# A change to a kernel

A Trainium2 kernel in raw Bass. Each change is traced through the code before it is run; then its result is given, and at the end why.

## The inputs

From the reference program:

~~~python
kernel_name = 'mk_adaln_attn_ffn_d2_seqx_r8_8de148'
~~~

The reference program's inputs, by name, type and shape:

~~~text
x: float32 [16, 128, 128]
cond_1024: float32 [16, 128]
L0_attn_key: float32 [256, 2, 128]
L0_attn_value: float32 [256, 2, 128]
L0_attn_in_proj_weight: float32 [384, 128]
L0_attn_out_weight: float32 [128, 128]
L0_cond2_weight_matrix: float32 [256, 128]
L0_cond2_W_proj: float32 [128, 128]
L0_cond2_b_proj: float32 [128]
L0_ffn_W_fc: float32 [512, 128]
L0_ffn_b_fc: float32 [512]
L0_ffn_A_fc: float32 [16, 128]
L0_ffn_B_fc: float32 [512, 16]
L0_ffn_W_proj: float32 [128, 512]
L0_ffn_b_proj: float32 [128]
L0_ffn_A_proj: float32 [16, 512]
L0_ffn_B_proj: float32 [128, 16]
L1_cond_Wx: float32 [128, 128]
L1_cond_Wh: float32 [128, 128]
L1_cond_b: float32 [128]
L1_attn_w_a: float32 [128, 128]
L1_attn_w_x: float32 [128, 128]
L1_attn_w_out: float32 [128, 64]
L1_attn_mat_v_real: float32 [64, 64]
L1_attn_mat_v_imag: float32 [64, 64]
L1_attn_last_hidden_real: float32 [64]
L1_attn_last_hidden_imag: float32 [64]
L1_cond2_Wxz: float32 [128, 128]
L1_cond2_bxz: float32 [128]
L1_cond2_Whz: float32 [128, 128]
L1_cond2_bhz: float32 [128]
L1_cond2_Wxr: float32 [128, 128]
L1_cond2_bxr: float32 [128]
L1_cond2_Whr: float32 [128, 128]
L1_cond2_bhr: float32 [128]
L1_cond2_Wxh: float32 [128, 128]
L1_cond2_bxh: float32 [128]
L1_cond2_Whh: float32 [128, 128]
L1_cond2_bhh: float32 [128]
L1_cond2_Whq: float32 [128, 128]
L1_cond2_bhq: float32 [128]
L1_ffn_Win: float32 [128, 64]
L1_ffn_bin_: float32 [64]
L1_ffn_W1: float32 [64, 16]
L1_ffn_b1: float32 [64, 16]
L1_ffn_W2: float32 [64, 16]
L1_ffn_b2: float32 [64]
L1_ffn_Wout: float32 [64, 128]
L1_ffn_bout: float32 [128]
~~~

## The kernel

This version passes the check below. Parts that the changes do not touch are left out, as marked.

~~~python
from contextlib import ExitStack
import numpy as np
import concourse.bass as bass
import concourse.mybir as mybir
F32 = mybir.dt.float32
F16 = mybir.dt.float16
BF16 = mybir.dt.bfloat16
I32 = mybir.dt.int32
ACT = mybir.ActivationFunctionType
ALU = mybir.AluOpType
AX = mybir.AxisListType
B, T, D = 16, 128, 128
TOK = B * T
# ... lines 14 to 17 left out
NI = 64
NK = 8
CT = 8
CH = CT * B
NCH = T // CT
TILE = 512
NT = TOK // TILE
HB = B // 2
NEWTON_PER_CHUNK = 3
RSQRT_MAGIC = float(0x5f3759df)
RSQRT_STEPS = 3
QMAX = 127.0
ROUND = 12582912.0
def bc(ap, axis, n):
    v = ap.unsqueeze(axis)
    return v.to_broadcast(list(v.shape[:axis]) + [n] + list(v.shape[axis + 1:]))
def build(nc, d, out):
    with ExitStack() as ctx:
        def sb(name, shape, dt=F32):
            return ctx.enter_context(nc.sbuf_tensor(name, shape, dt))
        def sem(name):
            return ctx.enter_context(nc.semaphore(name))
        psum = ctx.enter_context(nc.psum_tensor("psum", [128, 8, 512], F32))
        bank = [psum[:, i, :] for i in range(8)]
        x_all = sb("x_all", [128, TOK])
        cond = sb("cond", [128, B])
        w_qkv = sb("w_qkv", [128, 3, 128])
        w_o = sb("w_o", [128, 128])
        ident = sb("ident", [128, 128])
        ones = sb("ones", [128, 128])
        kmask = sb("kmask", [128, 8])
        vmask = sb("vmask", [128, 8])
        rep_f = sb("rep_f", [128, CT, 128])
        rep = sb("rep", [128, CT, 128], BF16)
        c2_w = sb("c2_w", [128, 3, 128])
        c2_b = sb("c2_b", [128, 1])
        w_ff = sb("w_ff", [128, 2, F])
        a_ff = sb("a_ff", [R, 128 + F])
# ... lines 56 to 62 stand in the diff
        v_ri = sb("v_ri", [64, 2, 128])
        a_t = sb("a_t", [128, 128])
# ... lines 65 to 71 stand in the diff
        b_in = sb("b_in", [128, 1])
        w1 = sb("w1", [128, NK])
        b1 = sb("b1", [128, NK])
        w2 = sb("w2", [128, NK])
        b2 = sb("b2", [64, 1])
        w_y = sb("w_y", [128, 128])
        b_y = sb("b_y", [128, 1])
# ... lines 79 to 112 left out
        w_eff = sb("w_eff", [128, 2, F])
        u_c2 = sb("u_c2", [128, B])
# ... lines 115 to 120 stand in the diff
        c_lo = sb("c_lo", [128, B], F16)
        r_hi = sb("r_hi", [128, B], F16)
        r_lo = sb("r_lo", [128, B], F16)
        h_rnn = sb("h_rnn", [128, 2, CT, B])
        ax = sb("ax", [128, 2, 2, NI])
        ax2 = sb("ax2", [128, 2, 2, NI])
        mag = sb("mag", [128, 2, NI])
        rsq = sb("rsq", [128, 2, NI])
        rsq_t = sb("rsq_t", [128, 2, NI])
        rsq_u = sb("rsq_u", [128, 2, NI])
        root = sb("root", [128, 2, NI])
        den_a = sb("den_a", [128, NI])
        inv_a = sb("inv_a", [128, NI])
        fac_a = sb("fac_a", [128, NI])
        a4 = sb("a4", [128, NI, 4])
# ... lines 136 to 141 stand in the diff
        vinv_r = sb("vinv_r", [128, 128])
        vinv_i = sb("vinv_i", [128, 128])
        g_out = sb("g_out", [128, 2, 3, 128])
        g_r = sb("g_r", [128, B])
        g_z = sb("g_z", [128, B])
        g_omz = sb("g_omz", [128, B])
        g_zh = sb("g_zh", [128, B])
        g_ht = sb("g_ht", [128, B])
        g_p = sb("g_p", [128, B])
        rh = sb("rh", [128, B])
        rh_hi = sb("rh_hi", [128, B], F16)
        rh_lo = sb("rh_lo", [128, B], F16)
        hg = sb("hg", [128, 2, CT, B])
        hg_hi = sb("hg_hi", [128, B], F16)
        hg_lo = sb("hg_lo", [128, B], F16)
# ... lines 157 to 164 stand in the diff
            sem(n) for n in ("c_prod", "c_sum", "c_max", "c_sub", "c_exp", "c_tot", "c_rec", "c_wts"))
        (w_dve, w_pe, w_act) = (sem(n) for n in ("setup_dve", "setup_pe", "setup_act"))
        (s_qin, s_qkv, s_qpar, s_kbd, s_v1, s_v2, s_vs, s_vrep, s_vbd, s_sc, s_pmax, s_psub, s_exp, s_psum, s_prec,
         s_pt, s_ptb, s_pv, s_att, s_attt, s_attc, s_o, s_res) = (sem(n) for n in (
             "s_qin", "s_qkv", "s_qpar", "s_kbd", "s_v1", "s_v2", "s_vs", "s_vrep", "s_vbd", "s_sc", "s_pmax",
             "s_psub", "s_exp", "s_psum", "s_prec", "s_pt", "s_ptb", "s_pv", "s_att", "s_attt", "s_attc", "s_o",
# ... lines 171 to 178 stand in the diff
             "u_mm", "u_cp", "s_init", "s_m", "s_red", "s_s", "y_mm", "x_1", "v_inv", "v_out"))
# ... lines 180 to 187 stand in the diff
            sp.dma_start(x_all[:, :], d["x"]).then_inc(ld_x, 16)
            sp.dma_start(cond[:, :], d["cond"]).then_inc(ld_x, 16)
            for dst, src in ((w_qkv[:, :, :], "w_qkv"), (w_o[:, :], "w_o"), (ident[:, :], "ident"),
                             (kmask[:, :], "kmask"), (vmask[:, :], "vmask"), (rep_f[:, :, :], "rep")):
                sp.dma_start(dst, d[src]).then_inc(ld_att, 16)
            for dst, src in ((a_t[:, :], "a_t"), (a_n[:, :], "a_n")):
                sp.dma_start(dst, d[src]).then_inc(ld_v, 16)
            for dst, src in ((w_ff[:, :, :], "w_ff"), (a_ff[:, :], "a_ff"), (b_ff[:, :], "b_ff"),
# ... lines 196 to 204 stand in the diff
                sp.dma_start(dst, d[src]).then_inc(ld_l1, 16)
            with sp.Fori(0, NCH // 2) as p:
                sp.wait_ge(q_x, p + 1)
# ... lines 208 to 214 stand in the diff
            pool.memset(q_par[:, :, :, :], 0.0).then_inc(zeros_set, 1)
            pool.memset(pt_par[:, :, :, :], 0.0).then_inc(zeros_set, 1)
            pool.memset(vinv_r[:, :], 0.0).then_inc(zeros_set, 1)
            pool.memset(g_out[:, :, :, :], 0.0).then_inc(zeros_set, 1)
            pool.memset(vinv_i[:, :], 0.0).then_inc(zeros_set, 1)
            pool.memset(s_end[:, :, :], 0.0).then_inc(zeros_set, 1)
            pool.wait_ge(ld_att, ATT_LOADS)
            pool.tensor_copy(rep[:, :, :], rep_f[:, :, :]).then_inc(rep_set, 1)
            pool.wait_ge(ld_rec, 16)
            pool.tensor_copy(w_hi[:, :, :], w_rec[:, :, :]).then_inc(split_w, 1)
# ... lines 225 to 233 stand in the diff
            pe.wait_ge(w_dve, 2)
            pe.matmul(bank[7][:, 0:1], ones[:, :], fro[:, 0:1], start=True, stop=True).then_inc(w_pe, 1)
            for t in range(NT):
# ... lines 237 to 239 left out
                pe.matmul(bank[t % 2][:, :], ones[:, :], prod[:, t, :], start=True, stop=True).then_inc(c_sum, 1)
            pe.wait_ge(ld_att, ATT_LOADS)
            pe.wait_ge(w_dve, 7)
            pe.matmul(bank[6][0:2, 0:128], wmax[:, :], ident[:, :], start=True, stop=True).then_inc(w_pe, 1)
# ... lines 244 to 247 left out
            for k in range(FB):
                mm = pe.matmul(bank[5][:, 128 * k:128 * k + 128], a_ff[:, 128 + 128 * k:256 + 128 * k],
# ... lines 250 to 273 left out
            def attention(c, par, last):
# ... lines 275 to 300 left out
                for h in range(2):
                    mm = pe.transpose(bank[5][:, 128 * h:128 * h + 128], probs[:, 8 * h:8 * h + 8, :], ident[:, :])
# ... lines 303 to 306 left out
                for g in range(4):
                    for h in range(2):
                        for o in range(2):
                            mm = pe.matmul(bank[6][32 * g:32 * g + 32, 64 * h:64 * h + 64],
# ... lines 311 to 329 left out
            for t in range(NT):
# ... lines 331 to 342 left out
                for k in range(FB):
                    pe.wait_ge(f_ge, FB * t + k + 1)
                    mm = pe.matmul(bank[6][:, :], w_eff[:, 1, 128 * k:128 * k + 128], g_ff[:, t % 2, k, :],
                                   start=(k == 0), stop=(k == FB - 1))
                mm.then_inc(f_pr, 1)
# ... lines 348 to 364 stand in the diff
                pe.matmul(ps, w_hi[:, w, :], hi, start=False, stop=False, skip_group_check=True)
                lo_ready()
                pe.matmul(ps, w_lo[:, w, :], lo, start=False, stop=False, skip_group_check=True)
# ... lines 368 to 385 stand in the diff
                        hi, lo = (c_hi, c_lo) if start else (r_hi, r_lo)
# ... lines 387 to 452 stand in the diff
        def _(act):
            for t in range(NT):
                act.wait_ge(c_sub, t + 1)
                act.activation(wts[:, TILE * t:TILE * t + TILE], prod[:, t, :], ACT.Exp,
                               scale=float(D) ** -0.5).then_inc(c_exp, 1)
            act.wait_ge(w_pe, 6)
            act.activation(u_c2[:, :], bank[3][:, 0:B], ACT.Gelu, bias=c2_b[:, 0:1]).then_inc(w_act, 1)
            def newton_ev(n):
                act.wait_ge(n_x, n + 1)
                act.activation(xx[:, :, :], bank[7][:, 128:384], ACT.Copy).then_inc(n_ev, 1)
            def attention(c, par, last):
# ... lines 464 to 468 left out
                for o in range(2):
                    src = bank[5][:, 0:256].rearrange("p (h g o s) -> p h g o s", h=2, g=4, o=2)[:, :, :, o, :]
                    dst = pt_par[:, o, :, :].rearrange("p h (g o s) -> p h g o s", g=4, o=2)[:, :, :, o, :]
# ... lines 472 to 483 left out
            attention(NCH - 1, 1, True)
            for t in range(NT):
                for k in range(FB):
                    act.wait_ge(f_fc, FB * t + k + 1)
                    if t >= 2 and k == 0:
# ... lines 489 to 529 stand in the diff
            dve.wait_ge(ld_v, V_LOADS)
            dve.tensor_tensor(dd[:, :], a_n[:, :], a_n[:, :], ALU.mult).then_inc(w_dve, 1)
            dve.wait_ge(w_dve, 1)
            dve.tensor_reduce(fro[:, 0:1], dd[:, :], AX.X, ALU.add).then_inc(w_dve, 1)
# ... lines 534 to 683 left out
            dve.tensor_copy(vinv_r[0:64, 0:64], xx[0:64, 1, 0:64]).then_inc(v_inv, 1)
            dve.tensor_copy(vinv_r[64:128, 64:128], xx[64:128, 1, 64:128]).then_inc(v_inv, 1)
            dve.tensor_copy(vinv_i[0:64, 0:64], xx[0:64, 1, 64:128]).then_inc(v_inv, 1)
            dve.tensor_scalar(vinv_i[64:128, 64:128], xx[64:128, 1, 0:64], -1.0, None, ALU.mult).then_inc(v_inv, 1)
            dve.wait_ge(ld_l1, L1_LOADS)
            dve.tensor_copy(h0_3[:, 1:3], h0_ri[:, :]).then_inc(h0_set, 1)
            dve.tensor_scalar(h0_3[:, 0:1], h0_ri[:, 1:2], -1.0, None, ALU.mult).then_inc(h0_set, 1)
            dve.wait_ge(o_mm, 1)
            for h in range(2):
                rows = slice(64 * h, 64 * h + 64)
# ... lines 694 to 737 stand in the diff
                dve.wait_ge(a_fac, c1 + 1)
                dve.tensor_tensor(a4[:, :, 0:4:3], bc(ax[:, 0, 0, :], 2, 2), bc(fac_a[:, :], 2, 2), ALU.mult)
# ... lines 740 to 777 stand in the diff
                        dve.tensor_tensor(rh_hi[:, :], g_r[:, :], before, ALU.mult).then_inc(g_rh16, 1)
                        dve.tensor_tensor(rh[:, :], g_r[:, :], before, ALU.mult).then_inc(g_rh, 1)
                        dve.wait_ge(g_rh, n + 1)
                        dve.tensor_tensor(rh_lo[:, :], rh[:, :], rh_hi[:, :], ALU.subtract).then_inc(g_rlo, 1)
                        dve.wait_ge(g_zs, n + 1)
                        dve.tensor_tensor(g_zh[:, :], g_z[:, :], before, ALU.mult).then_inc(g_zhs, 1)
# ... lines 784 to 810 stand in the diff
                        dve.tensor_tensor(g_p[:, :], g_omz[:, :], g_ht[:, :], ALU.mult).then_inc(g_ps, 1)
# ... lines 812 to 852 stand in the diff
    from concourse.bass_utils import run_bass_kernel_spmd
    a = {k: np.asarray(v) for k, v in inputs.items()}
    cat, col = np.concatenate, lambda v: v.reshape(-1, 1)
    v_re, v_im = a["L1_attn_mat_v_real"], a["L1_attn_mat_v_imag"]
    w_a, w_x = (a[n].reshape(NI, 2, D).transpose(2, 1, 0) for n in ("L1_attn_w_a", "L1_attn_w_x"))
# ... lines 858 to 862 left out
    arrays = {
# ... lines 864 to 873 left out
        "w_ff": np.stack([a["L0_ffn_W_fc"].T, a["L0_ffn_W_proj"].T.reshape(FB, 128, D).transpose(1, 0, 2).reshape(128, F)], 1),
        "a_ff": cat([a["L0_ffn_A_fc"], a["L0_ffn_A_proj"]], 1),
        "b_ff": cat([a["L0_ffn_B_fc"].T, a["L0_ffn_B_proj"].T], 1),
        "bias_ff": cat([a["L0_ffn_b_fc"].reshape(FB, 128).T, col(a["L0_ffn_b_proj"])], 1),
        "c2_w": np.stack([a["L0_cond2_W_proj"], a["L0_cond2_weight_matrix"][:D], a["L0_cond2_weight_matrix"][D:]], 1),
# ... lines 879 to 891 stand in the diff
        "b_in": twice(col(a["L1_ffn_bin_"])),
        "w1": pairs(a["L1_ffn_W1"]),
        "b1": pairs(a["L1_ffn_b1"]),
        "w2": pairs(a["L1_ffn_W2"]),
        "b2": col(a["L1_ffn_b2"]),
# ... lines 897 to 907 left out
~~~

## The check

Each version is built for the chip and then run in the instruction-level simulator with its race detector on. The run must end, and the outputs must be finite and agree with the reference within bounds. A version can fail by a data race, a semaphore race, a deadlock, NaN or inf, wrong values, a read of memory that it has not written, or a refusal by the build. The simulator fills memory that was never written with NaN and refuses most reads of bytes that still belong to an earlier tile. The race detector takes semaphore waits and drains, with what follows from them, as order. Queue order serves between TensorE's matmuls and transposes, except in the row-tile case below; on another engine it does not order a compute instruction's write after an earlier compute instruction's read, whatever the distance. It also counts as data races, when nothing orders them, two engines on one PSUM bank and 32-partition quadrant, reads included; two matmuls from different row tiles of one tiling mode into one bank and quadrant; and two Pool instructions in which different Q7 cores both read or both write the same 16 partitions, the cores being counted from each operand's start partition. A wait on an engine's compute instruction covers its earlier compute instructions. Most reads of SBUF or PSUM bytes last written under another tensor's name are refused, padding included.

## Change 1, to the kernel above

~~~diff
--- before.py
+++ after.py
@@ -56,7 +56,6 @@
         b_ff = sb("b_ff", [R, F + 128])
         bias_ff = sb("bias_ff", [128, FB + 1])
         w_rnn = sb("w_rnn", [128, 128])
-        b_rnn = sb("b_rnn", [1, 128])
         w_rec = sb("w_rec", [128, 4, 128])
         w_ax = sb("w_ax", [128, 4, NI])
         w_out2 = sb("w_out2", [128, 128])
@@ -65,7 +64,7 @@
         a_n = sb("a_n", [128, 128])
         h0_ri = sb("h0_ri", [128, 2])
         w_gx = sb("w_gx", [128, 3, 128])
-        b_gx = sb("b_gx", [2, 3, 128])
+        b_in4 = sb("b_in4", [2, 4, 128])
         w_q = sb("w_q", [128, 128])
         b_q = sb("b_q", [128, 1])
         w_in = sb("w_in", [128, 128])
@@ -115,6 +114,9 @@
         u_pr = sb("u_pr", [128, B])
         logits = sb("logits", [128, 2, TILE])
         g_ff = sb("g_ff", [128, 2, FB, TILE])
+        b_s = sb("b_s", [2, 3, 4, 128], BF16)
+        b_r1 = sb("b_r1", [2, 4, 128])
+        ones_b = sb("ones_b", [2, 128], BF16)
         w_hi = sb("w_hi", [128, 4, 128], F16)
         w_lo = sb("w_lo", [128, 4, 128], F16)
         c_hi = sb("c_hi", [128, B], F16)
@@ -136,6 +138,7 @@
         xc = sb("xc", [128, 2, 3, CT + 1, HB])
         h0_3 = sb("h0_3", [128, 3])
         m3 = sb("m3", [128, NI, 2, 3])
+        u_first = sb("u_first", [128, HB, 2])
         s_w = sb("s_w", [128, HB, 2])
         s_end = sb("s_end", [128, HB, 2])
         s_all = sb("s_all", [128, 2, NI])
@@ -157,8 +160,8 @@
         y_g = sb("y_g", [128, 2 * CH])
         s_ff = sb("s_ff", [128, 2 * CH])
         relu = sb("relu", [128, NK, 2 * CH])
-        w2y = sb("w2y", [128, NK, 128])
-        o_bias = sb("o_bias", [128, 1])
+        w2_d = sb("w2_d", [128, NK, 64])
+        g_s = sb("g_s", [64, 2 * CH])
         ld_x, ld_att, ld_ff, ld_v, ld_rec, ld_l1 = (sem(n) for n in ("ld_x", "ld_att", "ld_ff", "ld_v", "ld_rec", "ld_l1"))
         zeros_set, rep_set, q_setup, h0_set, s_div = (sem(n) for n in ("zeros_set", "rep_set", "q_setup", "h0_set", "s_div"))
         (c_prod, c_sum, c_max, c_sub, c_exp, c_tot, c_rec, c_wts) = (
@@ -171,8 +174,8 @@
              "s_res"))
         (n_t, n_d, n_x, n_ev) = (sem(n) for n in ("n_t", "n_d", "n_x", "n_ev"))
         (f_lg, f_lgc, f_fc, f_ge, f_pr, f_x) = (sem(n) for n in ("f_lg", "f_lgc", "f_fc", "f_ge", "f_pr", "f_x"))
-        (split_w, split_c, r_mm, r_h16, r_h, r_low) = (
-            sem(n) for n in ("split_w", "split_c", "r_mm", "r_h16", "r_h", "r_low"))
+        (split_w, split_b, split_c, r_mm, r_h16, r_h, r_low) = (
+            sem(n) for n in ("split_w", "split_b", "split_c", "r_mm", "r_h16", "r_h", "r_low"))
         (a_mm, a_cp, a_sq, a_mag, a_y, a_yy, a_myy, a_den, a_inv, a_root, a_fac, a_a4, a_xc, a_roll, a_xn, u_mm, u_cp, s_init, s_m, s_red, s_s,
          y_mm, x_1, v_inv, v_out) = (sem(n) for n in (
              "a_mm", "a_cp", "a_sq", "a_mag", "a_y", "a_yy", "a_myy", "a_den", "a_inv", "a_root", "a_fac", "a_a4", "a_xc", "a_roll", "a_xn",
@@ -180,8 +183,8 @@
         (g_rmm, g_zmm, g_cmm, g_rs, g_zs, g_oz, g_hs, g_rh16, g_rh, g_rlo, g_zhs, g_ps, g_h16, g_h, g_hlo) = (
             sem(n) for n in ("g_rmm", "g_zmm", "g_cmm", "g_rs", "g_zs", "g_oz", "g_hs", "g_rh16", "g_rh", "g_rlo",
                              "g_zhs", "g_ps", "g_h16", "g_h", "g_hlo"))
-        (y_pe, y_cp, i_mm, i_cp, q_re, q_mm, q_x, w2_set, o_set, o_mm, o_cp, stored) = (sem(n) for n in (
-            "y_pe", "y_cp", "i_mm", "i_cp", "q_re", "q_mm", "q_x", "w2_set", "o_set", "o_mm", "o_cp", "stored"))
+        (y_pe, y_cp, i_mm, i_cp, q_re, q_mm, q_x, w2_set, o_mm, g_mm, g_cp, stored) = (sem(n) for n in (
+            "y_pe", "y_cp", "i_mm", "i_cp", "q_re", "q_mm", "q_x", "w2_set", "o_mm", "g_mm", "g_cp", "stored"))
         block = ctx.enter_context(nc.Block())
         @block.sync
         def _(sp):
@@ -196,9 +199,9 @@
                              (bias_ff[:, :], "bias_ff"), (c2_w[:, :, :], "c2_w"), (c2_b[:, :], "c2_b")):
                 sp.dma_start(dst, d[src]).then_inc(ld_ff, 16)
             sp.dma_start(w_rec[:, :, :], d["w_rec"]).then_inc(ld_rec, 16)
-            for dst, src in ((w_rnn[:, :], "w_rnn"), (b_rnn[:, :], "b_rnn"), (w_ax[:, :, :], "w_ax"),
+            for dst, src in ((w_rnn[:, :], "w_rnn"), (w_ax[:, :, :], "w_ax"),
                              (w_out2[:, :], "w_out2"), (v_ri[:, :, :], "v_ri"), (h0_ri[:, :], "h0_ri"),
-                             (w_gx[:, :, :], "w_gx"), (b_gx[:, :, :], "b_gx"), (w_q[:, :], "w_q"),
+                             (w_gx[:, :, :], "w_gx"), (b_in4[:, :, :], "b_in4"), (w_q[:, :], "w_q"),
                              (b_q[:, :], "b_q"), (w_in[:, :], "w_in"), (b_in[:, :], "b_in"), (w1[:, :], "w1"),
                              (b1[:, :], "b1"), (w2[:, :], "w2"), (b2[:, :], "b2"), (w_y[:, :], "w_y"),
                              (b_y[:, :], "b_y")):
@@ -208,7 +211,7 @@
                 sp.dma_start(out[:, bass.ds(p * 2 * CH, 2 * CH)],
                              x_all[:, bass.ds(p * 2 * CH, 2 * CH)]).then_inc(stored, 16)
             sp.wait_ge(stored, 16 * (NCH // 2))
-        ATT_LOADS, FF_LOADS, V_LOADS, L1_LOADS = 16 * 6, 16 * 6, 16 * 2, 16 * 18
+        ATT_LOADS, FF_LOADS, V_LOADS, L1_LOADS = 16 * 6, 16 * 6, 16 * 2, 16 * 17
         @block.gpsimd
         def _(pool):
             pool.memset(ones[:, :], 1.0).then_inc(zeros_set, 1)
@@ -225,9 +228,26 @@
             pool.wait_ge(split_w, 1)
             pool.tensor_tensor(w_lo[:, :, :], w_rec[:, :, :], w_hi[:, :, :], ALU.subtract).then_inc(split_w, 1)
             pool.wait_ge(ld_l1, L1_LOADS)
-            for k in range(NK):
-                pool.tensor_scalar(w2y[:, k, :], w_y[:, :], w2[:, k:k + 1], None, ALU.mult).then_inc(w2_set, 1)
+            pool.wait_ge(split_w, 2)
+            for i, half in enumerate((slice(0, 64), slice(64, 128))):
+                if i:
+                    pool.wait_ge(w2_set, 1)
+                pool.tensor_tensor(w2_d[half, :, :], bc(ident[half, half], 1, NK), bc(w2[half, :], 2, 64),
+                                   ALU.mult).then_inc(w2_set, 1)
+            pool.wait_ge(w2_set, 2)
+            pool.memset(ones_b[:, :], 1.0).then_inc(split_b, 1)
+            pool.tensor_copy(b_s[:, 0, :, :], b_in4[:, :, :]).then_inc(split_b, 1)
+            pool.wait_ge(split_b, 2)
+            pool.tensor_tensor(b_r1[:, :, :], b_in4[:, :, :], b_s[:, 0, :, :], ALU.subtract).then_inc(split_b, 1)
+            pool.wait_ge(split_b, 3)
+            pool.tensor_copy(b_s[:, 1, :, :], b_r1[:, :, :]).then_inc(split_b, 1)
+            pool.wait_ge(split_b, 4)
+            pool.tensor_tensor(b_s[:, 2, :, :], b_r1[:, :, :], b_s[:, 1, :, :], ALU.subtract).then_inc(split_b, 1)
         ZEROS = 7
+        FFN_AT = ({0: (1,), 1: (2,), 2: (3, 4), 3: (5, 6), 4: (7,)}, {5: (0,)})
+        RELU_AT = ({0: (5,), 1: (6,), 3: (7,)}, {4: (0,), 5: (1, 2), 6: (3, 4)})
+        def gate(w, par):
+            return bank[2 * par + w % 2][:, CH * (w // 2):CH * (w // 2) + CH]
         @block.tensor
         def _(pe):
             pe.wait_ge(zeros_set, ZEROS)
@@ -348,17 +368,26 @@
             pe.wait_ge(ld_l1, L1_LOADS)
             pe.wait_ge(f_x, NT)
             for k in range(2):
-                pe.matmul(bank[7][:, 128 * k:128 * k + 128], v_ri[:, k, :], w_out2[0:64, :],
-                          start=True, stop=True)
-            pe.matmul(bank[7][:, 256:257], w_y[0:64, :], b2[:, :], start=True, stop=True).then_inc(o_mm, 1)
+                mm = pe.matmul(bank[7][:, 128 * k:128 * k + 128], v_ri[:, k, :], w_out2[0:64, :],
+                               start=True, stop=True)
+            mm.then_inc(o_mm, 1)
             pe.wait_ge(split_w, 2)
-            pe.wait_ge(w2_set, NK)
+            pe.wait_ge(split_b, 5)
+            pe.wait_ge(w2_set, 2)
             pe.wait_ge(split_c, 2)
+            pe.wait_ge(v_out, 6)
+            def bias(ps, w, first):
+                for part in range(3):
+                    pe.matmul(ps, b_s[:, part, w, :], ones_b[:, :], start=(first and part == 0), stop=False,
+                              skip_group_check=True)
             def rnn_in(k, par):
-                pe.matmul(bank[5][:, CH * par:CH * par + CH], w_rnn[:, :], x_all[:, bass.ds(k * CH, CH)],
-                          start=True, stop=False, skip_group_check=True)
-                pe.matmul(bank[5][:, CH * par:CH * par + CH], b_rnn[:, :], ones[0:1, :], start=False, stop=False,
+                ps = bank[5][:, CH * par:CH * par + CH]
+                bias(ps, 3, True)
+                pe.matmul(ps, w_rnn[:, :], x_all[:, bass.ds(k * CH, CH)], start=False, stop=False,
                           skip_group_check=True)
+            def gate_x(w, par, c):
+                pe.matmul(gate(w, par), w_gx[:, w, :], x_all[:, bass.ds(c * CH, CH)], start=False,
+                          stop=False, skip_group_check=True)
             def four(ps, w, hi, lo, hi_ready, lo_ready, done):
                 hi_ready()
                 pe.matmul(ps, w_lo[:, w, :], hi, start=False, stop=False, skip_group_check=True)
@@ -368,18 +397,42 @@
                 pe.matmul(ps, w_hi[:, w, :], lo, start=False, stop=True, skip_group_check=True).then_inc(done, 1)
             def nothing():
                 pass
-            def tick(k, par, rnn, scan, gru, y_, ffn, pair):
-                c1, c2, c3 = k - 1, k - 2, k - 3
+            def scan_ax(par, parts):
+                for i in parts:
+                    h, w = i // 4, i % 4
+                    mm = pe.matmul(bank[4][64 * h:64 * h + 64, NI * w:NI * w + NI], w_ax[:, w, :],
+                                   h_rnn[:, par, :, HB * h:HB * h + HB], start=True, stop=True)
+                    if i == 7:
+                        mm.then_inc(a_mm, 1)
+            def scan_y(par, parts):
+                for i in parts:
+                    h, w = i // 3, i % 3
+                    ps = bank[6][:, 0:CH].rearrange("p (t b) -> p t b", b=B)[:, :, HB * h:HB * h + HB]
+                    rhs = s_all[:, w, :] if w < 2 else xc[:, par, 1, 1:CT + 1, :]
+                    mm = pe.matmul(ps, g_out[:, h, w, :], rhs, start=(i == 0), stop=(i == 5),
+                                   skip_group_check=True)
+                    if i == 5:
+                        mm.then_inc(y_mm, 1)
+            def ffn_g(pair, kks):
+                for kk in kks:
+                    pe.wait_ge(q_re, NK * pair + kk + 1)
+                    mm = pe.matmul(bank[7][0:64, 0:2 * CH], w2_d[:, kk, :], relu[:, kk, :],
+                                   start=(kk == 0), stop=(kk == NK - 1))
+                    if kk == NK - 1:
+                        mm.then_inc(g_mm, 1)
+            def tick(k, par, rnn, front, scan, gru, y_, ffn, pair):
+                c1, c2, c3, c4 = k - 1, k - 2, k - 3, k - 4
+                odd = 1 - par
                 for j in range(CT):
                     if gru:
-                        n = CT * c2 + j
-                        start = isinstance(c2, int) and c2 == 0 and j == 0
-                        cols = slice(CH * par + B * j, CH * par + B * j + B)
+                        n = CT * c3 + j
+                        start = isinstance(c3, int) and c3 == 0 and j == 0
+                        cols = slice(B * j, B * j + B)
                         hi, lo = (c_hi, c_lo) if start else (hg_hi, hg_lo)
-                        four(bank[0][:, cols], 1, hi[:, :], lo[:, :],
+                        four(gate(0, odd)[:, cols], 1, hi[:, :], lo[:, :],
                              nothing if start else lambda: pe.wait_ge(g_h16, n),
                              nothing if start else lambda: pe.wait_ge(g_hlo, n), g_rmm)
-                        four(bank[1][:, cols], 2, hi[:, :], lo[:, :], nothing, nothing, g_zmm)
+                        four(gate(1, odd)[:, cols], 2, hi[:, :], lo[:, :], nothing, nothing, g_zmm)
                     if rnn:
                         m = CT * k + j
                         start = isinstance(k, int) and k == 0 and j == 0
@@ -387,66 +440,66 @@
                         four(bank[5][:, CH * par + B * j:CH * par + B * j + B], 0, hi[:, :], lo[:, :],
                              nothing if start else lambda: pe.wait_ge(r_h16, m),
                              nothing if start else lambda: pe.wait_ge(r_low, m), r_mm)
-                    if gru:
-                        four(bank[2 + par][:, cols], 3, rh_hi[:, :], rh_lo[:, :],
-                             lambda: pe.wait_ge(g_rh16, n + 1), lambda: pe.wait_ge(g_rlo, n + 1), g_cmm)
-                    if scan and j == 0:
+                    if front and j == 0:
                         pe.wait_ge(r_h, CT * c1 + CT)
-                        for h in range(2):
-                            for w in range(4):
-                                mm = pe.matmul(bank[4][64 * h:64 * h + 64, NI * w:NI * w + NI], w_ax[:, w, :],
-                                               h_rnn[:, 1 - par, :, HB * h:HB * h + HB], start=True, stop=True)
-                        mm.then_inc(a_mm, 1)
-                    if y_ and j == 1:
-                        pe.wait_ge(g_h, CT * c3 + CT)
-                        half = 1 - par
-                        pe.matmul(bank[6][:, CH * half:CH * half + CH], w_q[:, :], hg[:, half, :, :],
+                        if not (isinstance(c1, int) and c1 == 0):
+                            pe.wait_ge(u_cp, c1)
+                        scan_ax(odd, (0, 1))
+                    if front and j == 1:
+                        scan_ax(odd, (4, 5))
+                    if y_ and j == 2:
+                        pe.wait_ge(g_h, CT * c4 + CT)
+                        pe.matmul(bank[6][:, CH * par:CH * par + CH], w_q[:, :], hg[:, par, :, :],
                                   start=True, stop=True).then_inc(y_pe, 1)
                     if scan and j == 3:
-                        if isinstance(c1, int) and c1 == 0:
-                            pe.wait_ge(v_inv, 4)
+                        bias(gate(0, par), 0, True)
+                        bias(gate(1, par), 1, True)
+                        bias(gate(2, par), 2, False)
+                    if scan and j == 4:
+                        pe.wait_ge(s_s, c2 + 1)
+                        if y_:
+                            pe.wait_ge(y_cp, c4 + 1)
+                        scan_y(par, (0, 1))
+                    if scan and j == 5:
+                        scan_y(par, (4, 5))
+                    if scan and j == 6:
+                        pe.wait_ge(x_1, c2 + 1)
+                        gate_x(0, par, c2)
+                    if front and j == 7:
+                        pe.wait_ge(a_xc, c1 + 1)
+                        pe.wait_ge(a_roll, c1 + 1)
+                        pe.matmul(bank[4][:, 256:384], vinv_r[:, :], xc[:, odd, 1:3, 0:CT, :],
+                                  start=True, stop=False)
+                    if gru:
+                        four(gate(2, odd)[:, cols], 3, rh_hi[:, :], rh_lo[:, :],
+                             lambda: pe.wait_ge(g_rh16, n + 1), lambda: pe.wait_ge(g_rlo, n + 1), g_cmm)
+                    if front and j == 0:
+                        scan_ax(odd, (2, 3))
+                    if front and j == 1:
+                        scan_ax(odd, (6, 7))
+                    if scan and j == 4:
+                        scan_y(par, (2, 3))
+                    if scan and j == 6:
+                        gate_x(1, par, c2)
+                        gate_x(2, par, c2)
+                    if ffn and par == 1 and j == 3:
+                        pe.wait_ge(y_cp, c4 + 1)
+                        if isinstance(pair, int) and pair > 0:
+                            pe.wait_ge(q_x, pair)
+                        pe.matmul(bank[7][:, 256:512], w_in[:, :], y_g[:, :], start=True, stop=True).then_inc(i_mm, 1)
+                    if ffn:
+                        ffn_g(pair, FFN_AT[par].get(j, ()))
+                    if ffn and par == 0 and j == 5:
+                        pe.wait_ge(g_cp, pair + 1)
+                        pe.matmul(bank[7][:, 256:512], w_y[0:64, :], g_s[:, :], start=True, stop=True).then_inc(q_mm, 1)
+                    if front and j == 7:
                         pe.wait_ge(a_xn, c1 + 1)
-                        x_ri = xc[:, 1 - par, 1:3, 0:CT, :]
-                        x_nr = xc[:, 1 - par, 0:2, 0:CT, :]
-                        pe.matmul(bank[4][:, 256:384], vinv_r[:, :], x_ri, start=True, stop=False)
-                        pe.matmul(bank[4][:, 256:384], vinv_i[:, :], x_nr, start=False, stop=True).then_inc(u_mm, 1)
-                    if ffn and par == 0 and j == 2:
-                        pe.wait_ge(y_cp, c3 + 1)
-                        pe.matmul(bank[6][:, 256:512], w_in[:, :], y_g[:, :], start=True, stop=True).then_inc(i_mm, 1)
-                    if ffn and (par == 0 and j >= 4 or par == 1 and j < 4):
-                        kk = j - 4 if par == 0 else j + 4
-                        pe.wait_ge(q_re, NK * pair + kk + 1)
-                        mm = pe.matmul(bank[7][:, 0:2 * CH], w2y[:, kk, :], relu[:, kk, :],
-                                       start=(kk == 0), stop=(kk == NK - 1))
-                        if kk == NK - 1:
-                            mm.then_inc(q_mm, 1)
-                    if scan and j == 6:
-                        pe.wait_ge(s_s, c1 + 1)
-                        if y_:
-                            pe.wait_ge(y_cp, c3 + 1)
-                        if isinstance(c1, int) and c1 == 0:
-                            pe.wait_ge(v_out, 6)
-                        for h in range(2):
-                            ps = bank[6][:, 0:CH].rearrange("p (t b) -> p t b", b=B)[:, :, HB * h:HB * h + HB]
-                            for w in range(3):
-                                rhs = s_all[:, w, :] if w < 2 else xc[:, 1 - par, 1, 1:CT + 1, :]
-                                mm = pe.matmul(ps, g_out[:, h, w, :], rhs, start=(h == 0 and w == 0),
-                                               stop=(h == 1 and w == 2), skip_group_check=True)
-                        mm.then_inc(y_mm, 1)
-                    if j == CT - 1 and rnn is True and not (isinstance(k, int) and k == NCH - 1):
+                        pe.matmul(bank[4][:, 256:384], vinv_i[:, :], xc[:, odd, 0:2, 0:CT, :],
+                                  start=False, stop=True).then_inc(u_mm, 1)
+                    if j == 7 and rnn is True and not (isinstance(k, int) and k == NCH - 1):
                         pe.wait_ge(r_h, CT * k + CT)
-                        rnn_in(k + 1, 1 - par)
-                    if scan and j == CT - 1:
-                        pe.wait_ge(x_1, c1 + 1)
-                        if gru:
-                            pe.wait_ge(g_oz, CT * c2 + CT)
-                        at = slice(CH * (1 - par), CH * (1 - par) + CH)
-                        for w, at_bank in ((0, 0), (1, 1), (2, 3 - par)):
-                            ps = bank[at_bank][:, at]
-                            pe.matmul(ps, w_gx[:, w, :], x_all[:, bass.ds(c1 * CH, CH)], start=True,
-                                      stop=False, skip_group_check=True)
-                            pe.matmul(ps, b_gx[:, w, :], ones[0:2, :], start=False, stop=False,
-                                      skip_group_check=True)
+                        rnn_in(k + 1, odd)
+            pe.wait_ge(v_inv, 4)
             rnn_in(0, 0)
             run_ticks(pe, tick)
         @block.scalar
@@ -489,41 +542,72 @@
                         act.wait_ge(f_pr, t - 1)
                     act.activation(g_ff[:, t % 2, k, :], bank[2 + k][:, :], ACT.Gelu,
                                    bias=bias_ff[:, k:k + 1]).then_inc(f_ge, 1)
-            def tick(k, par, rnn, scan, gru, y_, ffn, pair):
-                c1, c2, c3 = k - 1, k - 2, k - 3
+            act.wait_ge(ld_l1, L1_LOADS)
+            act.wait_ge(h0_set, 2)
+            def square_step(c1, i):
+                act.wait_ge(a_y, (RSQRT_STEPS + 1) * c1 + i + 1)
+                act.activation(rsq_t[:, :, :], rsq[:, :, :], ACT.Square).then_inc(a_yy, 1)
+            def tick(k, par, rnn, front, scan, gru, y_, ffn, pair):
+                c1, c2, c3, c4 = k - 1, k - 2, k - 3, k - 4
+                odd = 1 - par
                 for j in range(CT):
+                    cols = slice(B * j, B * j + B)
                     if gru:
-                        n = CT * c2 + j
-                        cols = slice(CH * par + B * j, CH * par + B * j + B)
+                        n = CT * c3 + j
                         act.wait_ge(g_rmm, n + 1)
-                        act.activation(g_r[:, :], bank[0][:, cols], ACT.Sigmoid).then_inc(g_rs, 1)
+                        act.activation(g_r[:, :], gate(0, odd)[:, cols], ACT.Sigmoid).then_inc(g_rs, 1)
                         act.wait_ge(g_zmm, n + 1)
-                        act.activation(g_z[:, :], bank[1][:, cols], ACT.Sigmoid).then_inc(g_zs, 1)
-                        act.activation(g_omz[:, :], bank[1][:, cols], ACT.Sigmoid,
+                        act.activation(g_z[:, :], gate(1, odd)[:, cols], ACT.Sigmoid).then_inc(g_zs, 1)
+                        act.activation(g_omz[:, :], gate(1, odd)[:, cols], ACT.Sigmoid,
                                        scale=-1.0).then_inc(g_oz, 1)
                     if rnn:
                         m = CT * k + j
                         act.wait_ge(r_mm, m + 1)
                         ps = bank[5][:, CH * par + B * j:CH * par + B * j + B]
+                        act.activation(r_hi[:, :], ps, ACT.Tanh).then_inc(r_h16, 1)
                         act.activation(h_rnn[:, par, j, :], ps, ACT.Tanh).then_inc(r_h, 1)
+                    if ffn and par == 0 and j == 5:
+                        act.wait_ge(g_mm, pair + 1)
+                        act.activation(g_s[:, :], bank[7][0:64, 0:2 * CH], ACT.Identity,
+                                       bias=b2[:, 0:1]).then_inc(g_cp, 1)
+                    if front and j in (4, 5, 6):
+                        square_step(c1, j - 4)
+                    if front and j == 7:
+                        roll = xc[:, odd, :, 0, :]
+                        if isinstance(c1, int) and c1 == 0:
+                            act.activation(roll, h0_3[:, :].unsqueeze(2).to_broadcast([128, 3, HB]),
+                                           ACT.Copy).then_inc(a_roll, 1)
+                        else:
+                            act.activation(roll, xc[:, par, :, CT, :], ACT.Copy).then_inc(a_roll, 1)
+                        act.wait_ge(a_xc, c1 + 1)
+                        act.activation(xc[:, odd, 0, 1:CT + 1, :], xc[:, odd, 2, 1:CT + 1, :], ACT.Copy,
+                                       scale=-1.0).then_inc(a_xn, 1)
                     if gru:
                         act.wait_ge(g_cmm, n + 1)
-                        act.activation(g_ht[:, :], bank[2 + par][:, cols], ACT.Tanh).then_inc(g_hs, 1)
-                    if scan and j == 0:
+                        act.activation(g_ht[:, :], gate(2, odd)[:, cols], ACT.Tanh).then_inc(g_hs, 1)
+                    if front and j == 1:
                         act.wait_ge(a_mm, c1 + 1)
                         act.activation(ax2[:, :, :, :], bank[4][:, 0:256], ACT.Square).then_inc(a_sq, 1)
+                    if front and j == 2:
                         act.activation(ax[:, :, :, :], bank[4][:, 0:256], ACT.Copy).then_inc(a_cp, 1)
-                    if y_ and j == 1:
-                        half = 1 - par
-                        act.wait_ge(y_pe, c3 + 1)
-                        act.activation(y_g[:, CH * half:CH * half + CH], bank[6][:, CH * half:CH * half + CH],
+                    if y_ and j == 2:
+                        act.wait_ge(y_pe, c4 + 1)
+                        act.activation(y_g[:, CH * par:CH * par + CH], bank[6][:, CH * par:CH * par + CH],
                                        ACT.Identity, bias=b_q[:, 0:1]).then_inc(y_cp, 1)
-                    if ffn and (par == 0 and j >= 4 or par == 1 and j < 4):
-                        kk = j - 4 if par == 0 else j + 4
-                        if kk == 0:
-                            act.wait_ge(i_cp, pair + 1)
-                        act.activation(relu[:, kk, :], s_ff[:, :], ACT.Relu, bias=b1[:, kk:kk + 1],
-                                       scale=w1[:, kk:kk + 1]).then_inc(q_re, 1)
+                    if front and j == 7:
+                        act.wait_ge(u_mm, c1 + 1)
+                        u = bank[4][:, 256:384].rearrange("p (c n) -> p n c", c=2)
+                        act.activation(u_first[:, :, :], u[:, 0:HB, :], ACT.Copy)
+                        act.activation(m3[:, 0:NI - HB, :, 2], u[:, HB:NI, :], ACT.Copy).then_inc(u_cp, 1)
+                    if ffn and par == 1 and j == 4:
+                        act.wait_ge(i_mm, pair + 1)
+                        act.activation(s_ff[:, :], bank[7][:, 256:512], ACT.Identity,
+                                       bias=b_in[:, 0:1]).then_inc(i_cp, 1)
+                        act.wait_ge(i_cp, pair + 1)
+                    if ffn:
+                        for kk in RELU_AT[par].get(j, ()):
+                            act.activation(relu[:, kk, :], s_ff[:, :], ACT.Relu, bias=b1[:, kk:kk + 1],
+                                           scale=w1[:, kk:kk + 1]).then_inc(q_re, 1)
             run_ticks(act, tick)
         @block.vector
         def _(dve):
@@ -694,44 +778,33 @@
                 dve.tensor_copy(g_out[rows, h, 0, :], bank[7][rows, 0:128]).then_inc(v_out, 1)
                 dve.tensor_scalar(g_out[rows, h, 1, :], bank[7][rows, 128:256], -1.0, None, ALU.mult).then_inc(v_out, 1)
                 dve.tensor_copy(g_out[rows, h, 2, :], w_out2[rows, :]).then_inc(v_out, 1)
-            dve.tensor_tensor(o_bias[:, :], bank[7][:, 256:257], b_y[:, :], ALU.add).then_inc(o_set, 1)
-            dve.wait_ge(h0_set, 2)
-            dve.wait_ge(o_set, 1)
-            def rsqrt_guess(c1):
+            def magnitude(c1):
                 dve.wait_ge(a_sq, c1 + 1)
                 dve.tensor_tensor(mag[:, :, :], ax2[:, :, 0, :], ax2[:, :, 1, :], ALU.add).then_inc(a_mag, 1)
+            def rsqrt_guess(c1):
                 dve.wait_ge(a_mag, c1 + 1)
                 dve.tensor_scalar(rsq[:, :, :].bitcast(I32), mag[:, :, :].bitcast(I32), -0.5, RSQRT_MAGIC,
                                   ALU.mult, ALU.add).then_inc(a_y, 1)
-            def rsqrt_step(c1, i):
-                n = RSQRT_STEPS * c1 + i
-                dve.wait_ge(a_y, (RSQRT_STEPS + 1) * c1 + i + 1)
-                dve.tensor_tensor(rsq_t[:, :, :], rsq[:, :, :], rsq[:, :, :], ALU.mult).then_inc(a_yy, 1)
-                dve.wait_ge(a_yy, n + 1)
+            def rsqrt_u(c1, i):
+                dve.wait_ge(a_yy, RSQRT_STEPS * c1 + i + 1)
                 dve.scalar_tensor_tensor(rsq_u[:, :, :], rsq_t[:, :, :], -0.5, mag[:, :, :],
                                          ALU.mult, ALU.mult).then_inc(a_myy, 1)
-                dve.wait_ge(a_myy, n + 1)
+            def rsqrt_y(c1, i):
+                dve.wait_ge(a_myy, RSQRT_STEPS * c1 + i + 1)
                 dve.scalar_tensor_tensor(rsq[:, :, :], rsq_u[:, :, :], 1.5, rsq[:, :, :],
                                          ALU.add, ALU.mult).then_inc(a_y, 1)
-            def scan_inputs(c1, par, first):
-                roll = xc[:, par, :, 0, :]
-                if first:
-                    dve.tensor_copy(roll, h0_3[:, :].unsqueeze(2).to_broadcast([128, 3, HB])).then_inc(a_roll, 1)
-                else:
-                    dve.tensor_copy(roll, xc[:, 1 - par, :, CT, :]).then_inc(a_roll, 1)
+            def scan_inputs(c1, par):
                 dve.wait_ge(a_y, (RSQRT_STEPS + 1) * (c1 + 1))
                 dve.tensor_tensor(root[:, :, :], mag[:, :, :], rsq[:, :, :], ALU.mult).then_inc(a_root, 1)
                 dve.wait_ge(a_root, c1 + 1)
                 dve.wait_ge(a_cp, c1 + 1)
                 dve.tensor_tensor(xc[:, par, 1:3, 1:CT + 1, :].rearrange("p c t b -> p c (t b)"), ax[:, 1, :, :],
                                   bc(root[:, 1, :], 1, 2), ALU.mult).then_inc(a_xc, 1)
-                dve.wait_ge(a_xc, c1 + 1)
-                dve.tensor_scalar(xc[:, par, 0, 1:CT + 1, :], xc[:, par, 2, 1:CT + 1, :], -1.0, None,
-                                  ALU.mult).then_inc(a_xn, 1)
-            def gate_factor(c1):
+            def a_inverse(c1):
                 dve.tensor_scalar(den_a[:, :], mag[:, 0, :], 1.0, None, ALU.add).then_inc(a_den, 1)
                 dve.wait_ge(a_den, c1 + 1)
                 dve.reciprocal(inv_a[:, :], den_a[:, :]).then_inc(a_inv, 1)
+            def gate_factor(c1):
                 dve.wait_ge(a_inv, c1 + 1)
                 dve.tensor_tensor(fac_a[:, :], root[:, 0, :], inv_a[:, :], ALU.mult).then_inc(a_fac, 1)
             def a_quads(c1):
@@ -740,38 +813,34 @@
                 dve.tensor_tensor(a4[:, :, 2], ax[:, 0, 1, :], fac_a[:, :], ALU.mult)
                 dve.scalar_tensor_tensor(a4[:, :, 1], ax[:, 0, 1, :], -1.0, fac_a[:, :],
                                          ALU.mult, ALU.mult).then_inc(a_a4, 1)
-            def scan_start(c1):
-                dve.wait_ge(u_mm, c1 + 1)
-                u = bank[4][:, 256:384].rearrange("p (c n) -> p c n", c=2)
-                dve.tensor_tensor(s_w[:, :, :], s_end[:, :, :], u[:, :, 0:HB].rearrange("p c b -> p b c"),
-                                  ALU.add).then_inc(s_init, 1)
-                dve.tensor_copy(m3[:, 0:NI - HB, :, 2].rearrange("p n c -> p c n"), u[:, :, HB:NI]).then_inc(u_cp, 1)
-                dve.wait_ge(s_init, c1 + 1)
-                dve.wait_ge(a_a4, c1 + 1)
-            def scan_step(c1, j):
-                n = CT * c1 + j
-                if j >= 1:
-                    dve.wait_ge(s_red, n)
-                at = slice(HB * j, HB * j + HB)
+            def scan_start(c2):
+                dve.wait_ge(u_cp, c2 + 1)
+                dve.tensor_tensor(s_w[:, :, :], s_end[:, :, :], u_first[:, :, :], ALU.add).then_inc(s_init, 1)
+                dve.wait_ge(s_init, c2 + 1)
+                dve.wait_ge(a_a4, c2 + 1)
+            def scan_mul(c2, i):
+                if i >= 1:
+                    dve.wait_ge(s_red, CT * c2 + i)
+                at = slice(HB * i, HB * i + HB)
                 dve.tensor_tensor(m3[:, at, :, 0:2], a4[:, at, :].rearrange("p b (c k) -> p b c k", c=2),
                                   bc(s_w[:, :, :], 2, 2), ALU.mult).then_inc(s_m, 1)
-                dve.wait_ge(s_m, n + 1)
-                if j < CT - 1:
-                    if j == 0:
-                        dve.wait_ge(u_cp, c1 + 1)
+            def scan_sum(c2, i):
+                dve.wait_ge(s_m, CT * c2 + i + 1)
+                at = slice(HB * i, HB * i + HB)
+                if i < CT - 1:
                     dve.tensor_reduce(s_w[:, :, :], m3[:, at, :, :], AX.X, ALU.add).then_inc(s_red, 1)
                 else:
                     dve.tensor_reduce(s_end[:, :, :], m3[:, at, :, 0:2], AX.X, ALU.add).then_inc(s_red, 1)
                     dve.tensor_tensor(s_all[:, :, :].rearrange("p c n -> p n c"), m3[:, :, :, 0], m3[:, :, :, 1],
                                       ALU.add).then_inc(s_s, 1)
-                    dve.wait_ge(s_red, n + 1)
-            def tick(k, par, rnn, scan, gru, y_, ffn, pair):
-                c1, c2, c3 = k - 1, k - 2, k - 3
+            def tick(k, par, rnn, front, scan, gru, y_, ffn, pair):
+                c1, c2, c3, c4 = k - 1, k - 2, k - 3, k - 4
+                odd = 1 - par
                 for j in range(CT):
                     if gru:
-                        n = CT * c2 + j
-                        start = isinstance(c2, int) and c2 == 0 and j == 0
-                        before = cond[:, :] if start else hg[:, par, j - 1, :] if j else hg[:, 1 - par, CT - 1, :]
+                        n = CT * c3 + j
+                        start = isinstance(c3, int) and c3 == 0 and j == 0
+                        before = cond[:, :] if start else hg[:, odd, j - 1, :] if j else hg[:, par, CT - 1, :]
                         dve.wait_ge(g_rs, n + 1)
                         if not start:
                             dve.wait_ge(g_h, n)
@@ -784,27 +853,15 @@
                     if rnn:
                         m = CT * k + j
                         dve.wait_ge(r_h, m + 1)
-                        dve.tensor_copy(r_hi[:, :], h_rnn[:, par, j, :]).then_inc(r_h16, 1)
-                        dve.wait_ge(r_h16, m + 1)
                         dve.tensor_tensor(r_lo[:, :], h_rnn[:, par, j, :], r_hi[:, :], ALU.subtract).then_inc(r_low, 1)
-                    if scan:
-                        if j == 1:
-                            rsqrt_step(c1, 0)
-                        if j == 2:
-                            rsqrt_step(c1, 2)
-                        if j == 3:
-                            gate_factor(c1)
-                        if j in (4, 5):
-                            if j == 4:
-                                scan_start(c1)
-                            scan_step(c1, 3 * j - 12)
-                        if j == 6:
-                            scan_step(c1, 6)
-                            scan_step(c1, 7)
-                        if j == 7:
-                            dve.wait_ge(y_mm, c1 + 1)
-                            x1 = x_all[:, bass.ds(c1 * CH, CH)]
-                            dve.tensor_tensor(x1, bank[6][:, 0:CH], x1, ALU.add).then_inc(x_1, 1)
+                    if scan and j == 0:
+                        scan_start(c2)
+                    if scan and j < 4:
+                        scan_mul(c2, 2 * j)
+                    if front and j in (4, 5, 6):
+                        rsqrt_u(c1, j - 4)
+                    if front and j == 7:
+                        gate_factor(c1)
                     if gru:
                         dve.wait_ge(g_hs, n + 1)
                         dve.wait_ge(g_oz, n + 1)
@@ -812,41 +869,46 @@
                         dve.wait_ge(g_ps, n + 1)
                         dve.wait_ge(g_zhs, n + 1)
                         dve.tensor_tensor(hg_hi[:, :], g_p[:, :], g_zh[:, :], ALU.add).then_inc(g_h16, 1)
-                        dve.tensor_tensor(hg[:, par, j, :], g_p[:, :], g_zh[:, :], ALU.add).then_inc(g_h, 1)
+                        dve.tensor_tensor(hg[:, odd, j, :], g_p[:, :], g_zh[:, :], ALU.add).then_inc(g_h, 1)
                         dve.wait_ge(g_h, n + 1)
-                        dve.tensor_tensor(hg_lo[:, :], hg[:, par, j, :], hg_hi[:, :], ALU.subtract).then_inc(g_hlo, 1)
-                    if scan:
-                        if j == 0:
-                            rsqrt_guess(c1)
-                        if j == 1:
-                            rsqrt_step(c1, 1)
-                        if j == 2:
-                            scan_inputs(c1, 1 - par, isinstance(c1, int) and c1 == 0)
-                        if j == 3:
-                            a_quads(c1)
-                        if j in (4, 5):
-                            scan_step(c1, 3 * j - 11)
-                            scan_step(c1, 3 * j - 10)
-                    if ffn and par == 0 and j == 2:
-                        dve.wait_ge(i_mm, pair + 1)
-                        dve.tensor_scalar(s_ff[:, :], bank[6][:, 256:512], b_in[:, 0:1], None,
-                                          ALU.add).then_inc(i_cp, 1)
-                    if ffn and par == 1 and j == 4:
+                        dve.tensor_tensor(hg_lo[:, :], hg[:, odd, j, :], hg_hi[:, :], ALU.subtract).then_inc(g_hlo, 1)
+                    if scan and j < 4:
+                        scan_sum(c2, 2 * j)
+                        scan_mul(c2, 2 * j + 1)
+                    if front and j == 2:
+                        magnitude(c1)
+                    if front and j == 3:
+                        rsqrt_guess(c1)
+                    if scan and j < 4:
+                        scan_sum(c2, 2 * j + 1)
+                    if scan and j == 5:
+                        dve.wait_ge(y_mm, c2 + 1)
+                        x1 = x_all[:, bass.ds(c2 * CH, CH)]
+                        dve.tensor_tensor(x1, bank[6][:, 0:CH], x1, ALU.add).then_inc(x_1, 1)
+                    if front and j in (4, 5, 6):
+                        rsqrt_y(c1, j - 4)
+                    if front and j == 4:
+                        a_inverse(c1)
+                    if front and j == 6:
+                        scan_inputs(c1, odd)
+                    if front and j == 7:
+                        a_quads(c1)
+                    if ffn and par == 0 and j == 6:
                         dve.wait_ge(q_mm, pair + 1)
                         at = bass.ds(pair * 2 * CH, 2 * CH)
-                        dve.scalar_tensor_tensor(x_all[:, at], bank[7][:, 0:2 * CH], o_bias[:, 0:1], x_all[:, at],
+                        dve.scalar_tensor_tensor(x_all[:, at], bank[7][:, 256:512], b_y[:, 0:1], x_all[:, at],
                                                  ALU.add, ALU.add).then_inc(q_x, 1)
             run_ticks(dve, tick)
 def run_ticks(eng, tick):
     def one(k):
-        tick(k, k % 2, k < NCH, 1 <= k <= NCH, 2 <= k <= NCH + 1, 3 <= k <= NCH + 2,
-             4 <= k <= NCH + 3, k // 2 - 2)
-    for k in range(4):
+        tick(k, k % 2, k < NCH, 1 <= k <= NCH, 2 <= k <= NCH + 1, 3 <= k <= NCH + 2, 4 <= k <= NCH + 3,
+             5 <= k <= NCH + 4, (k - 5) // 2)
+    for k in range(5):
         one(k)
-    with eng.Fori(2, NCH // 2 - 1) as i:
-        tick(2 * i, 0, True, True, True, True, True, i - 2)
-        tick(2 * i + 1, 1, True, True, True, True, True, i - 2)
-    for k in range(NCH - 2, NCH + 4):
+    with eng.Fori(0, NCH // 2 - 3) as i:
+        tick(2 * i + 5, 1, True, True, True, True, True, True, i)
+        tick(2 * i + 6, 0, True, True, True, True, True, True, i)
+    for k in range(NCH - 1, NCH + 5):
         one(k)
 def kernel(**inputs):
     import concourse.bacc as bacc
@@ -879,13 +941,13 @@
         "c2_b": col(a["L0_cond2_b_proj"]),
         "w_rec": np.stack([a["L1_cond_Wh"], a["L1_cond2_Whr"].T, a["L1_cond2_Whz"].T, a["L1_cond2_Whh"].T], 1),
         "w_rnn": a["L1_cond_Wx"],
-        "b_rnn": a["L1_cond_b"].reshape(1, D),
         "w_ax": cat([w_a, w_x], 1),
         "w_out2": twice(a["L1_attn_w_out"].T),
         "v_ri": np.stack([cat([v_re, v_re], 1), cat([v_im, v_im], 1)], 1),
         "h0_ri": twice(np.stack([a["L1_attn_last_hidden_real"], a["L1_attn_last_hidden_imag"]], 1)),
         "w_gx": np.stack([a["L1_cond2_Wxr"].T, a["L1_cond2_Wxz"].T, a["L1_cond2_Wxh"].T], 1),
-        "b_gx": np.stack([np.stack([a["L1_cond2_b" + s + g] for g in "rzh"]) for s in "xh"]),
+        "b_in4": np.stack([np.stack([a["L1_cond2_b" + s + g] for g in "rzh"] + [last])
+                           for s, last in (("x", a["L1_cond_b"]), ("h", np.zeros(D, f32)))]),
         "w_q": a["L1_cond2_Whq"].T,
         "b_q": col(a["L1_cond2_bhq"]),
         "w_in": cat([a["L1_ffn_Win"], a["L1_ffn_Win"]], 1),
~~~

### Trace

1. The hunks, in the diff's order.
 - Tiles: `b_rnn`, `b_gx`, `w2y` and `o_bias` go. `b_in4`, `b_s`, `b_r1`, `ones_b`, `u_first`, `w2_d` and `g_s` come.
 - Semaphores: `o_set` and `o_cp` go; `split_b`, `g_mm` and `g_cp` come.
 - sync: one load fewer, so `L1_LOADS` is 16 * 17.
 - gpsimd: builds the diagonal `w2_d` (`w2_set` to 2) and the three-part bf16 biases (`split_b` to 5).
 - tensor: `gate(w, par)` rearranges the gates within banks 0 to 3; biases become bf16 matmuls; banks 4, 6 and 7 are rescheduled, and the FFN output goes through `g_s`.
 - scalar: writes `r_hi` straight from bank 5, and takes squares, roll copies, negation, `u_first`/`m3`, `s_ff` and `g_s`.
 - vector: loses those pieces, and the scan runs one tick later.
 - `run_ticks`: five prologue ticks, a loop from tick 5, last tick NCH + 4. Host: `b_in4` packed.

2. Load count. The new list is w_rnn, w_ax, w_out2, v_ri, h0_ri, w_gx, b_in4, w_q, b_q, w_in, b_in, w1, b1, w2, b2, w_y, b_y: 17 entries, agreeing with 16 * 17. The earlier list had 18. Closed.

3. Pool block. Does each read follow its writer? `w2_d` rows 0-63 and 64-127 read `ident` and `w2` at the same partitions, after the `ld_att` and `ld_l1` waits. Then `split_b` runs 1 (ones_b), 2 (b_s part 0), 3 (b_r1), 4 (part 1), 5 (part 2), with a wait before each dependent read. PE waits `split_b` 5 and `w2_set` 2 before `bias`. The operands are SBUF only. Closed.

4. Gate banks. CH = 128, so par 0 gives w=0 at bank 0 columns 0-127, w=2 at bank 0 columns 128-255, w=1 at bank 1; par 1 uses banks 2 and 3. At j == 3, `bias(gate(0, par), 0, True)` clears the bits of bank 2*par, and `bias(gate(2, par), 2, False)` then overwrites its own columns because its bits are clear, as the Trainium skill's PSUM page describes. Tick k consumes `gate(w, odd)`, the other bank pair. The previous tick's reads of the `par` pair ended before `g_h16` of its last step, which PE has already awaited by j == 1. Closed.

5. Gate 0 and gate 2 now share a bank. ACT reads gate 0 into `g_r` (`g_rs`); PE writes gate 2 after `g_rh16` n + 1, which DVE issues after `g_rs`. The next write of gate 0 waits `g_h16`, which follows `g_hs`. Gate 1 is read twice (`g_zs`, `g_oz`); DVE waits `g_oz` before the `g_h16` that releases PE. Closed by those waits.

6. Bank 5, the RNN. The old code had ACT make `h_rnn` (`r_h`), then DVE waited on `r_h` and copied to `r_hi` (`r_h16`). So `r_h16` implied that the only ACT read of bank 5 was complete. The lines are now:
 `act.activation(r_hi[:, :], ps, ACT.Tanh).then_inc(r_h16, 1)`
 `act.activation(h_rnn[:, par, j, :], ps, ACT.Tanh).then_inc(r_h, 1)`
 Both read `ps` in bank 5, and `r_h16` fires after the first alone. Is the second read ordered before PE's next write in that bank?

7. By hand, tick 0. `rnn_in(0, 0)` seeds bank 5 columns 0-127. At j = 0, m = 0, `start` is True, and PE writes columns 0-15 and raises `r_mm` to 1. ACT waits `r_mm` 1, reads columns 0-15 into `r_hi`, raises `r_h16` to 1, and then reads columns 0-15 again for `h_rnn`. Meanwhile at j = 1, m = 1, PE's `hi_ready` is `pe.wait_ge(r_h16, 1)`. The next instruction is `pe.matmul(ps, w_lo[:, w, :], hi, ...)` with `ps` = bank 5 columns 16-31, all four quadrants. The wait on `r_low` comes only before the later lo matmuls; `r_low` does follow `r_h`, but it is too late for the first hi matmul. Every other block of tick 0 is off (`front`, `scan`, `gru`, `y_`, `ffn` are False), so no other PE wait intervenes.

8. Does a different column help? No. The PSUM page says a TensorE write and a ScalarE read on one bank and quadrant collide even at disjoint columns, and the check counts that pair as a race. Waiting on `r_h16` covers ACT's earlier instructions, not the `h_rnn` activation after it. The suspicion stands.

9. Middle and last trips. At tick k, m = 8k + j, the same pair recurs: `r_h16` m is met by the `r_hi` of step m - 1, with that step's `h_rnn` read perhaps in flight. In later ticks PE does candidate, gate and scan work between, and some of its waits may cover the read; at tick 0 none does. The `rnn_in(k + 1, odd)` hand-over waits `r_h` CT*k + CT and is sound.

10. `r_hi` rewrite. ACT overwrites `r_hi` for m after `r_mm` m + 1; PE raised it after waiting `r_low` m, so DVE's read of the old `r_hi` is over. Closed.

11. Banks 4, 6, 7. `scan_ax` waits `u_cp` c1, ACT's last bank 4 read. In bank 6, `scan_y` waits `y_cp` c4 + 1, and the next `y_pe` write comes after `x_1` of the prior tick. In bank 7, the loop's `i_mm` skips the `q_x` wait for a register `pair`, but PE has by then awaited `g_h16` values that DVE raised after `q_x`. `g_s` is written before `g_cp`, which PE awaits. Nothing further is found there.

12. Moved copies. `u_first` and `m3[..., 2]` are written by ACT before `u_cp` c2 + 1, which `scan_start` waits on. The `s_w` and `s_end` reads follow `s_red` or `s_init`. The roll at c1 = 0 reads `h0_3` after `h0_set` 2. No value error or cyclic wait shows.

13. Weighing. The build seems to have nothing to refuse and no hang shows. The bank 5 pair at tick 0, j = 1 is unordered by any semaphore on every schedule and lies in the first recurrence steps. The forecast is a data race: ScalarE's second Tanh read against TensorE's next hi matmul in bank 5.

Verdict before the run: it fails with a data race (chance of passing: 4 in 100).

### Result

The version failed with a data race.

~~~text
PsumBankConflict: PSUM bank conflict (core 0): PE WRITE(psum) and the earlier Activation READ(psum) both use PSUM bank 5, partitions 0-31, and nothing orders them: the earlier instruction is Activation instruction #135 and engine PE is only synchronized with Activation instructions through #134.
Prior Instruction I-2948 : ACT Activation out=[dt.float32@h_rnn_set:[[256, 128], [1, 16]]] in=[dt.float32@psum_set+2560:[[4096, 128], [1, 16]], 0, 1, 0] func=ActivationFunctionType.Tanh  update:S[r_h]++1
Current Instruction I-825 :  PE Matmult wait:S[r_h16]>=1 out=[dt.float32@psum_set+2576:[[4096, 128], [1, 16]]] in=[dt.float16@r_hi_set:[[16, 128], [1, 16]], dt.float16@w_lo_set:[[512, 128], [1, 128]]] start_tensor_calc=False stop_tensor_calc=False tile_size=(128, 128) tile_position=(0, 0) 
~~~

## Trying a fix

Steps 6 to 8 found this: Activation I-2948, the `h_rnn` Tanh raising `r_h`, still reads bank 5 columns 0-15 when PE I-825 writes columns 16-31 after `r_h16` >= 1, which orders ScalarE only through #134. PE must wait on `r_h`, raised by the later read.

~~~diff
--- before.py
+++ after.py
@@ -439,5 +439,5 @@
                         hi, lo = (c_hi, c_lo) if start else (r_hi, r_lo)
                         four(bank[5][:, CH * par + B * j:CH * par + B * j + B], 0, hi[:, :], lo[:, :],
-                             nothing if start else lambda: pe.wait_ge(r_h16, m),
+                             nothing if start else lambda: pe.wait_ge(r_h, m),
                              nothing if start else lambda: pe.wait_ge(r_low, m), r_mm)
                     if front and j == 0:
~~~

The wait for `r_h` m covers both Tanh reads of step m - 1, and the `r_hi` write before them, so each first hi matmul in bank 5 is ordered. ScalarE raises `r_h` without needing that matmul, so no cycle appears. `r_h16` stays as an unwaited count. DVE already waits `r_h` before reading `r_hi`. The main risk is a second fault hidden behind this early one, in the rescheduled banks 4, 6 and 7 or the loop edges. Chance of passing: 86 in 100.

The patched version passed the check.

The run confirms that the `r_h` wait closes the race and that no other fault showed in the simulator; the patched version was not run on a chip. It is a cure with no more order than needed: the bank must be free of both reads. It gives up only the overlap of the `h_rnn` Tanh with the next hi matmul; direct `r_hi` stays. Awaiting `r_low` before the hi matmuls would order more than needed.

## Why change 1 failed

The check requires order between two engines on one PSUM bank and 32-partition quadrant, reads included. Before change 1, VectorE made `r_hi` only after `dve.wait_ge(r_h, m + 1)`, so `r_h16` implied that the single bank read was over.

A chip could read wrong data. The Trainium skill's PSUM page measures a TensorE write against a ScalarE read colliding even at disjoint columns, with wrong data read. This kernel on a chip: not run.

The trace in hindsight. Steps 6 to 8 decided it. Step 9 is false where it says of tick k "the same pair recurs". In ticks with `gru`, TensorE first awaits `g_h16` n, which VectorE raises after `dve.wait_ge(r_h, m + 1)` of the step before; at j == 0 of ticks 1 and later the `r_h` wait before `rnn_in` already orders it. The pair is open at j >= 1 of ticks 0 to 2. Step 12 is false in "`s_w` and `s_end` reads follow `s_red` or `s_init`". `scan_start` reads `s_end` before `s_init`, and the final `s_red` wait was removed. The order comes from `s_s`, awaited by TensorE before `y_mm`, which VectorE awaits at j == 5. The patched version's pass settles the doubts about banks 0 to 4, 6 and 7 for the simulator.

To carry over. When one PSUM read becomes two and each raises its own semaphore, check that some wait of TensorE before its next write to that bank and quadrant covers the later read, directly or through another engine's wait. Disjoint columns do not excuse it.
